# Causal multi-head attention with residual, layer norm and ternary linear layer

A Trainium2 kernel in raw Bass, and a series of changes to it. Each change is traced through the code, then its result is given.

The kernel runs attention for pairs of heads on 2 × 1024 tokens, with a first pair, a `Fori` loop and a last pair, each of four units of eight score tiles. The PE writes scores, transposes and projections to three PSUM buffers of two slots each, `scores`, `turned` and `ring`; ScalarE takes exponentials and high parts, VectorE takes row maxima, low parts, sums and norms, GpSimd builds constants and splits weights, and the sync queue issues every DMA. Attention operands are kept as a high and a low F32R part and multiplied in the three passes of `PASSES`. The order comes from hand-placed semaphores such as `scores_ready`, `max_ready`, `probs_ready`, `job_done` and `job_taken`, whose wait values are computed from the unit plans.

## The inputs

The reference program's inputs, by name, type and shape:

~~~text
L0_attn_x: float32 [2, 1024, 256]
L0_attn_W_Q: float32 [16, 128, 256]
L0_attn_W_K: float32 [16, 128, 256]
L0_attn_W_V: float32 [16, 128, 256]
L0_attn_W_O: float32 [16, 256, 128]
L0_ffn_weight: float32 [256, 256]
L0_ffn_bias: float32 [256]
L0_ffn_ln_gamma: float32 [256]
L0_ffn_ln_beta: float32 [256]
~~~

## The kernel

This version passes the check below.

~~~python
from contextlib import ExitStack
import concourse.bass as bass
from concourse import mybir
F32 = mybir.dt.float32
F32R = mybir.dt.float32r
BF16 = mybir.dt.bfloat16
ALU = mybir.AluOpType
ACT = mybir.ActivationFunctionType
AX_X = mybir.AxisListType.X
AX_XY = mybir.AxisListType.XY
P = 128
BANK = 512
WARM_UP = 48
LN_EPS = 1e-5
Q_EPS = 1e-5
MASKED = -1e30
HI, LO = 0, 1
PASSES = ((HI, LO), (LO, HI), (HI, HI))
NO_JOB = ("stats", "rstd", "norm", "inv", "wabs", "next", "turn", "pv_part")
NEXT, TURN = ("next", 0), ("turn", 0)
NO_SPLIT = ("o", "o_own", "wsum", "bw", "ff")
PROLOGUE = (
    ("stats", (0, 4)), ("rstd", (0, 4)), ("norm", (0, 4)), ("stats", (4, 4)), ("rstd", (4, 4)),
    ("x", (0, 4, 0)), ("x", (0, 4, 1)), ("norm", (4, 4)), ("stats", (8, 8)), ("qk0", 0), ("rstd", (8, 8)),
    ("qk0", 2),
)
UNIT = (
    (("qk", 0), NEXT),
    (("pv_part", 1), NEXT),
    (("pv", 1), ("o", 0), NEXT),
    (("qk", 2), NEXT),
    (("o", 1), ("qk", 1), NEXT),
    (NEXT, ("o", 2)),
    (("v", 0), ("qk", 3), NEXT, ("o", 3), ("v", 1)),
    (NEXT, ("pv", 0)),
)
UNIT_SCALAR = (
    (NEXT, ("qk", 0)),
    (NEXT,),
    (("pv", 1), NEXT, ("o", 0)),
    (("qk", 2), ("o", 1), NEXT),
    (("qk", 1), TURN, NEXT),
    (("o", 2), TURN, NEXT),
    (("v", 0), ("qk", 3), ("o", 3), NEXT, ("v", 1)),
    (("pv", 0), NEXT),
)
UNIT_VECTOR = (
    (NEXT, ("qk", 0)),
    (NEXT,),
    (("pv", 1), NEXT, ("o", 0)),
    (("qk", 2), NEXT, ("o", 1)),
    (NEXT, ("qk", 1)),
    (NEXT, ("o", 2)),
    (("v", 0), ("qk", 3), NEXT, ("o", 3), ("v", 1)),
    (NEXT, ("pv", 0)),
)
FIRST_UNIT = (
    (NEXT, ("x", (4, 4, 0)), ("x", (4, 4, 1))),
    (NEXT, ("norm", (8, 4)), ("qk0", 3), TURN, ("qk0", 1)),
    (NEXT, ("v0", 0), TURN, ("x", (8, 4, 0)), ("v0", 1), ("x", (8, 4, 1))),
    (("norm", (12, 4)), ("v0", 2), TURN, NEXT),
    (NEXT, ("x", (12, 4, 0)), ("v0", 3), TURN, ("x", (12, 4, 1)), ("pv", 0)),
    (("qk", 0), NEXT, ("qk", 2)),
    (("qk", 1), NEXT, ("qk", 3)),
    (("v", 0), NEXT, ("v", 1)),
)
LAST_BUT_ONE = (
    (NEXT, ("qk", 0), ("wabs", 0)),
    (NEXT, ("pv_part", 1)),
    (("pv", 1), NEXT, ("o", 0)),
    (("qk", 2), NEXT, ("o", 1), TURN, ("o", 2)),
    (("qk", 1), NEXT, ("o", 3)),
    (("wsum", 0), NEXT, ("stats", (0, 4)), ("qk", 3)),
    (NEXT, ("bw", 0), ("stats", (4, 4)), ("rstd", (0, 8)), ("norm", (0, 4))),
    (NEXT, ("pv", 0), ("xf", (0, 4, 0))),
)
LAST_UNIT = (
    (NEXT, ("xf", (0, 4, 1)), ("norm", (4, 4))),
    (("pv_part", 1), NEXT),
    (("pv", 1), NEXT, ("ff", 0), ("o", 0)),
    (NEXT, ("o", 1), ("o", 2), ("o", 3), ("ff", 1)),
    (NEXT, ("xf", (4, 4, 0)), ("xf", (4, 4, 1))),
    (NEXT, ("pv", 0), ("ff", 2)),
    (NEXT, ("inv", (0, 6)), ("o_own", 0), ("o_own", 1)),
    (NEXT, ("pv_q", 2), ("ff", 3), ("o_own", 2)),
)
EPILOGUE = (
    ("stats", (8, 6)), ("inv", (6, 2)), ("rstd", (8, 6)), ("pv_q", 3), ("norm", (8, 4)), ("xf", (8, 4, 0)),
    ("xf", (8, 4, 1)), ("norm", (12, 2)), ("o_own", 3), ("ff", 4), ("stats", (14, 2)), ("xf", (12, 2, 0)),
    ("xf", (12, 2, 1)), ("rstd", (14, 2)), ("norm", (14, 2)), ("ff", 5), ("ff", 6), ("xf", (14, 2, 0)),
    ("xf", (14, 2, 1)), ("ff", 7),
)
def jobs_in(items):
    return sum(kind not in NO_JOB for kind, _ in items)
def splits_in(items):
    return sum(kind not in NO_JOB + NO_SPLIT for kind, _ in items)
def in_full(slot):
    return slot if TURN in slot else slot + (TURN,)
def flat(unit):
    return [item for slot in unit for item in slot]
def attention_ffn(nc, x, wq, wk, wv, wo, wf, gamma, beta, bias, out):
    TOK, D = x.shape
    PAIRS = wq.shape[0]
    B = 2
    S = TOK // B
    E = P
    KD = D // P
    NT = TOK // P
    QT = S // P
    HALF = QT // 2
    UNITS = 2 * B
    LAST = PAIRS - 1
    SCALE = float(E) ** -0.5
    assert (D, E, QT, KD, S) == (256, P, 8, 2, 2 * BANK)
    x_v = x.rearrange("(n p) d -> p n d", p=P)
    out_v = out.rearrange("(n p) d -> p n d", p=P)
    def banks(t):
        return -(-(t + 1) // 4)
    GROUPS = sum(banks(t) for t in range(QT))
    def first_column(t):
        return P if t == BANK // P else 0
    def score_columns(t):
        return slice(first_column(t), first_column(t) + (t + 1) * P)
    def is_first(it):
        return isinstance(it, int) and it == 0
    def plan(it, k, unit=UNIT):
        if is_first(it) and k == 0:
            return FIRST_UNIT
        if isinstance(it, int) and it == LAST and k >= UNITS - 2:
            return (LAST_BUT_ONE, LAST_UNIT)[k - (UNITS - 2)]
        return unit
    def before(it, count):
        if is_first(it):
            return count(PROLOGUE)
        return it * (UNITS * count(flat(UNIT))) + (count(PROLOGUE) + count(flat(FIRST_UNIT)) - count(flat(UNIT)))
    def odd(it):
        return jobs_in(PROLOGUE) % 2 if is_first(it) else before(1, jobs_in) % 2
    for unit in (UNIT_SCALAR, UNIT_VECTOR):
        assert [i for i in flat(unit) if i[0] not in NO_JOB] == [i for i in flat(UNIT) if i[0] not in NO_JOB]
    assert UNITS * jobs_in(flat(UNIT)) % 2 == 0 and GROUPS % 2 == 0
    def job_at(it, k, item):
        n = 0
        for u in range(k + 1):
            for i in flat(plan(it, u)):
                n += i[0] not in NO_JOB
                if u == k and i == item:
                    return n
        raise AssertionError(item)
    def first_job(*item):
        items = list(PROLOGUE) + flat(FIRST_UNIT)
        return jobs_in(items[:items.index(item) + 1])
    with ExitStack() as ctx:
        def sb(name, shape, dt):
            return ctx.enter_context(nc.sbuf_tensor(name, shape, dt))
        def pb(name, shape, dt):
            return ctx.enter_context(nc.psum_tensor(name, shape, dt))
        def sem(name):
            return ctx.enter_context(nc.semaphore(name))
        scores = pb("scores", [P, 2, 2 * BANK], F32)
        turned = pb("turned", [P, 2, BANK], F32)
        ring = pb("ring", [P, 2, BANK], F32)
        xT = sb("xT", [P, 2, KD, TOK], F32R)
        qT = sb("qT", [P, 2, 2, S], F32R)
        kT = sb("kT", [P, 2, 2, S], F32R)
        v = sb("v", [P, B, 2, QT, 2 * E], F32R)
        pT0 = sb("pT0", [P, 2, HALF, BANK], F32R)
        pT1 = sb("pT1", [P, 2, QT, BANK], F32R)
        zT = sb("zT", [P, 2, S], F32R)
        acc = sb("acc", [P, NT, D], F32)
        probs = sb("probs", [P, 2, S], F32)
        norm = sb("norm", [P, 4, D], F32)
        wq_s = sb("wq_s", [P, 2, KD, 2 * E], F32R)
        wk_s = sb("wk_s", [P, 2, KD, 2 * E], F32R)
        wv_s = sb("wv_s", [P, 2, KD, 2 * E], F32R)
        wo_s = sb("wo_s", [P, 2, 2, D], F32R)
        wq_raw = sb("wq_raw", [P, KD, 2 * E], F32)
        wk_raw = sb("wk_raw", [P, KD, 2 * E], F32)
        wv_raw = sb("wv_raw", [P, KD, 2 * E], F32)
        wo_raw = wv_raw
        wf_s = sb("wf_s", [P, KD, D], F32R)
        bias_s = sb("bias_s", [P, D], F32)
        gamma_s = sb("gamma_s", [P, KD], F32)
        beta_s = sb("beta_s", [P, KD], F32)
        ident = sb("ident", [P, P], F32)
        ident_b = sb("ident_b", [P, P], BF16)
        mask = sb("mask", [P, P], BF16)
        one = sb("one", [P, 1], F32)
        zero = sb("zero", [P, 1], F32)
        eps = sb("eps", [P, 2], F32)
        negmax = sb("negmax", [P, 2], F32)
        rowsum = sb("rowsum", [P, 2, QT], F32)
        inv = sb("inv", [P, 2, QT], F32)
        stats = sb("stats", [P, NT, 6], F32)
        mv = sb("mv", [P, NT, 2], F32)
        std = sb("std", [P, NT], F32)
        rstd = sb("rstd", [P, NT], F32)
        wabs = sb("wabs", [P, 1], F32)
        thr = sb("thr", [P, 2], F32)
        unused = sb("unused", [P, 1], F32)
        wf_raw = wq_raw[:, :, 0:D]
        wf_neg = wk_raw[:, :, 0:D]
        x_in = [sem(f"x_in{g}") for g in range(4)]
        small_in = sem("small_in")
        wq_in, wk_in, wv_in, wo_in, wf_in = sem("wq_in"), sem("wk_in"), sem("wv_in"), sem("wo_in"), sem("wf_in")
        wq_ready, wk_ready, wv_ready, wo_ready = sem("wq_ready"), sem("wk_ready"), sem("wv_ready"), sem("wo_ready")
        hi_done = sem("hi_done")
        const_ready = sem("const_ready")
        dve_const = sem("dve_const")
        scores_ready = sem("scores_ready")
        max_ready = sem("max_ready")
        probs_ready = sem("probs_ready")
        turned_ready = sem("turned_ready")
        phi_ready = sem("phi_ready")
        plo_ready = sem("plo_ready")
        job_done = sem("job_done")
        jhi_ready = sem("jhi_ready")
        job_taken = sem("job_taken")
        inv_ready = sem("inv_ready")
        ln_step = sem("ln_step")
        std_ready = sem("std_ready")
        norm_ready = sem("norm_ready")
        wabs_ready = sem("wabs_ready")
        tern_step = sem("tern_step")
        wf_ready = sem("wf_ready")
        resid_ready = sem("resid_ready")
        stored = sem("stored")
        def f32(ap):
            return ap.bitcast(F32)
        ffn_job = {}
        n = before(LAST, jobs_in)
        for item in [i for k in range(UNITS) for i in flat(plan(LAST, k))] + list(EPILOGUE):
            n += item[0] not in NO_JOB
            if item[0] == "ff":
                ffn_job[item[1]] = n
        block = ctx.enter_context(nc.Block())
        @block.sync
        def _(sp):
            weights = ((wv_raw, wv, wv_in, wo_ready, 0), (wq_raw, wq, wq_in, wq_ready, 0),
                       (wk_raw, wk, wk_in, wk_ready, 0), (wo_raw, wo, wo_in, wv_ready, 1))
            wq_load, wk_load, wv_load = weights[1], weights[2], weights[0]
            for g, (dst, src, s, _, _) in enumerate((wq_load, wk_load, wv_load)):
                sp.dma_start(acc[:, 4 * g:4 * g + 4, :], x_v[:, 4 * g:4 * g + 4, :]).then_inc(x_in[g], 16)
                sp.dma_start(dst[:, :, :], src[0]).then_inc(s, 16)
            sp.dma_start(acc[:, 12:16, :], x_v[:, 12:16, :]).then_inc(x_in[3], 16)
            sp.dma_start(bias_s[:, :], bias.partition_broadcast(P)).then_inc(small_in, 16)
            sp.dma_start(gamma_s[:, :], gamma).then_inc(small_in, 16)
            sp.dma_start(beta_s[:, :], beta).then_inc(small_in, 16)
            sp.wait_ge(wv_ready, 1)
            sp.dma_start(wo_raw[:, :, :], wo[0]).then_inc(wo_in, 16)
            with sp.Fori(1, PAIRS) as it:
                for dst, src, s, split, more in weights:
                    sp.wait_ge(split, it + more)
                    sp.dma_start(dst[:, :, :], src[bass.ds(it, 1)].rearrange("a p k n -> p (a k) n")).then_inc(s, 16)
            sp.wait_ge(wq_ready, PAIRS)
            sp.dma_start(wf_raw, wf).then_inc(wf_in, 16)
            for c, jobs in ffn_job.items():
                sp.wait_ge(job_taken, jobs)
                tiles = slice(2 * c, 2 * c + 2)
                sp.dma_start(out_v[:, tiles, :], acc[:, tiles, :]).then_inc(stored, 16)
            sp.wait_ge(stored, 16 * (NT // 2))
        @block.gpsimd
        def _(pool):
            pool.memset(zero[:, :], 0.0).then_inc(const_ready, 1)
            pool.memset(ident[:, :], 0.0).then_inc(const_ready, 1)
            pool.memset(mask[:, :], 0.0).then_inc(const_ready, 1)
            pool.wait_ge(const_ready, 3)
            pool.affine_select(out=ident[:, :], in_=ident[:, :], compare_op=ALU.not_equal, fill=1.0, base=0,
                               pattern=[[-1, P]], channel_multiplier=1).then_inc(const_ready, 1)
            pool.affine_select(out=mask[:, :], in_=mask[:, :], compare_op=ALU.is_ge, fill=MASKED, base=0,
                               pattern=[[-1, P]], channel_multiplier=1).then_inc(const_ready, 1)
            pool.wait_ge(const_ready, 4)
            pool.tensor_copy(ident_b[:, :], ident[:, :]).then_inc(const_ready, 1)
            def split(raw, parts, loaded, ready, it, n):
                pool.wait_ge(loaded, it * 16 + 16)
                pool.tensor_tensor(parts[:, HI], raw[:, :, :], zero[:, :].unsqueeze(2).broadcast_to(raw.shape),
                                   ALU.add).then_inc(hi_done, 1)
                pool.wait_ge(hi_done, n + 1)
                pool.tensor_tensor(parts[:, LO], raw[:, :, :], f32(parts[:, HI]), ALU.subtract).then_inc(ready, 1)
            split(wq_raw, wq_s, wq_in, wq_ready, 0, 0)
            split(wk_raw, wk_s, wk_in, wk_ready, 0, 1)
            split(wv_raw, wv_s, wv_in, wv_ready, 0, 2)
            def pair(it, last):
                jobs = before(it, jobs_in)
                if not is_first(it):
                    pool.wait_ge(job_done, jobs + job_at(it, 0, ("o", 3)))
                split(wo_raw, wo_s, wo_in, wo_ready, it, it * 4 + 3)
                if not last:
                    pool.wait_ge(job_done, jobs + job_at(it, 1, ("v", 1)))
                    split(wv_raw, wv_s, wv_in, wv_ready, it + 1, it * 4 + 4)
                    pool.wait_ge(job_done, jobs + job_at(it, 2, ("qk", 1)))
                    split(wq_raw, wq_s, wq_in, wq_ready, it + 1, it * 4 + 5)
                    pool.wait_ge(job_done, jobs + job_at(it, 2, ("qk", 3)))
                    split(wk_raw, wk_s, wk_in, wk_ready, it + 1, it * 4 + 6)
            pair(0, False)
            with pool.Fori(1, LAST) as it:
                pair(it, False)
            pair(LAST, True)
            pool.wait_ge(job_taken, before(LAST, jobs_in) + job_at(LAST, UNITS - 2, ("bw", 0)))
            for n in range(NT):
                pool.wait_ge(norm_ready, NT + n + 1)
                pool.tensor_tensor(acc[:, n, :], acc[:, n, :], bias_s[:, :], ALU.add).then_inc(resid_ready, 1)
        @block.tensor
        def _(pe):
            def turn_norm(first, n, kd, before, dst):
                pe.wait_ge(norm_ready, before + first + n)
                for j in range(n):
                    mm = pe.transpose(dst[:, j * P:(j + 1) * P], norm[:, (first + j) % 4, kd * P:(kd + 1) * P], ident[:, :])
                return mm
            def project_qk(part, k, dst):
                w_s = wq_s if part < 2 else wk_s
                b, hh, c = k // 2, k % 2, part % 2
                cols = slice(b * S + c * BANK, b * S + (c + 1) * BANK)
                for i, (kd, (a, m)) in enumerate([(kd, p) for kd in range(KD) for p in PASSES]):
                    mm = pe.matmul(dst, w_s[:, a, kd, hh * E:(hh + 1) * E], xT[:, m, kd, cols],
                                   start=(i == 0), stop=(i == 3 * KD - 1))
                return mm
            def project_v(c, b, dst):
                for j in range(2):
                    tok = b * S + (2 * c + j) * P
                    for i, (kd, (a, m)) in enumerate([(kd, p) for kd in range(KD) for p in PASSES]):
                        mm = pe.matmul(dst[:, j * 2 * E:(j + 1) * 2 * E], xT[:, a, kd, tok:tok + P], wv_s[:, m, kd, :],
                                       start=(j == 0 and i == 0), stop=(i == 3 * KD - 1), skip_group_check=True)
                return mm
            def weighted_v(half, k, dst, keys):
                b, hh = k // 2, k % 2
                pT = pT1 if half else pT0
                n_keys = HALF * (half + 1)
                for j in keys:
                    lo = min(max(0, j - half * HALF) * P, BANK - 2 * P)
                    for i, (a, m) in enumerate(PASSES):
                        mm = pe.matmul(dst[:, lo:BANK], v[:, b, a, j, hh * E:(hh + 1) * E], pT[:, m, j, lo:BANK],
                                       start=(j == 0 and i == 0), stop=(j == n_keys - 1 and i == 2))
                return mm
            def weighted_v_tiles(c, k, dst):
                q = (2 * c - HALF) * P
                n_keys = 2 * c + 2
                for j in range(n_keys):
                    for i, (a, m) in enumerate(PASSES):
                        mm = pe.matmul(dst[:, 0:2 * P], v[:, k // 2, a, j, (k % 2) * E:(k % 2 + 1) * E],
                                       pT1[:, m, j, q:q + 2 * P], start=(j == 0 and i == 0), stop=(j == n_keys - 1 and i == 2))
                return mm
            def project_o(c, hh, dst):
                for j in range(2):
                    tok = (2 * c + j) * P
                    for i, (a, m) in enumerate(PASSES):
                        mm = pe.matmul(dst[:, j * D:(j + 1) * D], zT[:, a, tok:tok + P], wo_s[:, m, hh, :],
                                       start=(j == 0 and i == 0), stop=(i == 2), skip_group_check=True)
                return mm
            def project_ffn(c, dst):
                for j in range(2):
                    tok = (2 * c + j) * P
                    for i, (kd, a) in enumerate([(kd, a) for kd in range(KD) for a in (LO, HI)]):
                        mm = pe.matmul(dst[:, j * D:(j + 1) * D], xT[:, a, kd, tok:tok + P], wf_s[:, kd, :],
                                       start=(j == 0 and i == 0), stop=(i == 3), skip_group_check=True)
                return mm
            def score_tile(k, t):
                par = k % 2
                first = first_column(t)
                width = max(2, t + 1) * P
                for c in sorted({0, BANK - first}):
                    n = min(BANK - first, width) if c == 0 else width - c
                    if n <= 0:
                        continue
                    diagonal = c <= t * P < c + n
                    for i, (a, m) in enumerate(PASSES):
                        mm = pe.matmul(scores[:, t % 2, first + c:first + c + n], qT[:, par, a, t * P:(t + 1) * P],
                                       kT[:, par, m, c:c + n], start=(i == 0), stop=(i == 2 and not diagonal))
                    if diagonal:
                        own = scores[:, t % 2, first + t * P:first + (t + 1) * P]
                        mm = pe.matmul(own, ident_b[:, :], mask[:, :], start=False, stop=True)
                mm.then_inc(scores_ready, 1)
            def turn_tile(t, g, g0):
                for n in range(banks(t)):
                    if not isinstance(g0, int) or g0 + g + n >= 2:
                        pe.wait_ge(plo_ready, g0 + (g + n - 1))
                    for j in range(4 * n, min(4 * n + 4, t + 1)):
                        mm = pe.transpose(turned[:, (g + n) % 2, (j % 4) * P:(j % 4 + 1) * P],
                                          probs[:, t % 2, j * P:(j + 1) * P], ident[:, :])
                    mm.then_inc(turned_ready, 1)
            def run(item, n, jobs, parity, it, k, groups):
                kind, arg = item
                if kind in NO_JOB and kind != "pv_part":
                    return n
                dst = ring[:, (parity + n) % 2, :]
                if (kind, arg) == ("pv", 1):
                    pass
                elif not isinstance(jobs, int) or jobs + n >= 2:
                    pe.wait_ge(job_taken, jobs + (n - 1))
                if kind == "x":
                    mm = turn_norm(*arg, 0, dst)
                elif kind == "xf":
                    mm = turn_norm(*arg, NT, dst)
                elif kind == "qk0":
                    pe.wait_ge(job_taken, first_job("x", (4 * (arg % 2), 4, KD - 1)))
                    pe.wait_ge(wk_ready if arg >= 2 else wq_ready, 1)
                    mm = project_qk(arg, 0, dst)
                elif kind == "qk":
                    if k == UNITS - 1 and arg in (0, 2):
                        pe.wait_ge(wk_ready if arg else wq_ready, it + 2)
                    mm = project_qk(arg, (k + 1) % UNITS, dst)
                elif kind == "v0":
                    pe.wait_ge(job_taken, first_job("x", (4 * (arg // 2), 4, KD - 1)))
                    pe.wait_ge(wv_ready, 1)
                    mm = project_v(arg, 0, dst)
                elif kind == "v":
                    if is_first(it) and k < 2 and arg == 0:
                        pe.wait_ge(job_taken, first_job("x", (8 + 4 * k, 4, KD - 1)))
                    if k == 2 and arg == 0:
                        pe.wait_ge(wv_ready, it + 2)
                    mm = project_v(arg + 2 * (k % 2), (k // 2 + 1) % 2, dst)
                elif kind == "pv" and arg == 0:
                    pe.wait_ge(plo_ready, groups + (k * GROUPS + HALF))
                    if is_first(it) and k == 0:
                        pe.wait_ge(job_taken, first_job("v0", 1))
                    mm = weighted_v(0, k, dst, range(HALF))
                elif kind == "pv_part":
                    pe.wait_ge(plo_ready, groups + (k * GROUPS - 1))
                    if is_first(it) and k == 1:
                        pe.wait_ge(job_taken, first_job("v0", 3))
                    weighted_v(1, (k - 1) % UNITS, dst, range(HALF))
                    return n
                elif kind == "pv":
                    pe.wait_ge(plo_ready, groups + k * GROUPS)
                    mm = weighted_v(1, (k - 1) % UNITS, dst, range(HALF, QT))
                elif kind == "pv_q":
                    pe.wait_ge(plo_ready, groups + (UNITS - 1) * GROUPS + sum(banks(t) for t in range(2 * arg + 2)))
                    mm = weighted_v_tiles(arg, UNITS - 1, dst)
                elif kind == "o":
                    if k == 1 and arg == 0:
                        pe.wait_ge(wo_ready, it + 1)
                    if arg == 0 and k > 0:
                        pe.wait_ge(job_taken, jobs + job_at(it, k - 1, ("pv", 0)))
                    elif arg == 0:
                        pe.wait_ge(job_taken, jobs - (jobs_in(flat(UNIT)) - job_at(1, 0, ("pv", 0))))
                    elif arg == 2:
                        pe.wait_ge(job_taken, jobs + job_at(it, k, ("pv", 1)))
                    mm = project_o(arg, (k - 1) % 2, dst)
                elif kind == "o_own":
                    pe.wait_ge(job_taken, z_jobs[arg])
                    mm = project_o(arg, (UNITS - 1) % 2, dst)
                elif kind == "wsum":
                    pe.wait_ge(wabs_ready, 1)
                    mm = pe.matmul(dst[:, 0:1], one[:, :].broadcast_to([P, P]), wabs[:, :], start=True, stop=True)
                elif kind == "bw":
                    pe.wait_ge(wf_ready, 1)
                    pe.wait_ge(small_in, 48)
                    for kd in range(KD):
                        mm = pe.matmul(dst[:, 0:D], beta_s[:, kd:kd + 1].broadcast_to([P, P]), f32(wf_s[:, kd, :]),
                                       start=(kd == 0), stop=(kd == KD - 1))
                else:
                    pe.wait_ge(job_taken, xf_jobs[arg])
                    mm = project_ffn(arg, dst)
                mm.then_inc(job_done, 1)
                if kind == "xf":
                    for c in range(arg[0] // 2, (arg[0] + arg[1]) // 2):
                        xf_jobs[c] = jobs + n + 1
                elif kind == "pv" and arg == 0:
                    z_jobs[0] = z_jobs[1] = jobs + n + 1
                elif kind == "pv_q":
                    z_jobs[arg] = jobs + n + 1
                return n + 1
            z_jobs, xf_jobs = {}, {}
            pe.wait_ge(const_ready, 6)
            for _ in range(WARM_UP):
                pe.matmul(scores[:, 1, 0:P], ident_b[:, :], mask[:, :], start=True, stop=True)
            n = 0
            for item in PROLOGUE:
                n = run(item, n, 0, 0, 0, None, 0)
            pe.wait_ge(job_taken, max(first_job("qk0", 0), first_job("qk0", 2)))
            score_tile(0, 0)
            def pair(it, last):
                jobs, groups, tiles = before(it, jobs_in), it * (UNITS * GROUPS), it * (UNITS * QT)
                n, g = 0, 0
                for k in range(UNITS):
                    for t, slot in enumerate(plan(it, k)):
                        for item in in_full(slot):
                            if item == TURN:
                                pe.wait_ge(probs_ready, tiles + (k * QT + t + 1))
                                turn_tile(t, g, groups)
                            elif item != NEXT:
                                n = run(item, n, jobs, odd(it), it, k, groups)
                            elif t < QT - 1:
                                if is_first(it) and k == 0 and t + 1 == HALF:
                                    pe.wait_ge(job_taken, max(first_job("qk0", 1), first_job("qk0", 3)))
                                score_tile(k, t + 1)
                            elif not last or k < UNITS - 1:
                                pe.wait_ge(job_taken, jobs + job_at(it, k, ("qk", 3)))
                                score_tile((k + 1) % UNITS, 0)
                        g += banks(t)
                return jobs, n
            pair(0, False)
            with pe.Fori(1, LAST) as it:
                pair(it, False)
            jobs, n = pair(LAST, True)
            for item in EPILOGUE:
                n = run(item, n, jobs, odd(LAST), LAST, UNITS, LAST * UNITS * GROUPS)
        @block.scalar
        def _(act):
            def exp_tile(k, t, tile):
                act.wait_ge(max_ready, tile + 1)
                act.activation(probs[:, t % 2, 0:(t + 1) * P], scores[:, t % 2, score_columns(t)], ACT.Exp,
                               bias=negmax[:, t % 2:t % 2 + 1],
                               accum_out=rowsum[:, k % 2, t:t + 1]).then_inc(probs_ready, 1)
            def turned_hi(t, g, g0):
                pT = pT1 if t >= HALF else pT0
                q = (t % HALF) * P
                for n in range(banks(t)):
                    act.wait_ge(turned_ready, g0 + (g + n + 1))
                    w = min(4, t + 1 - 4 * n)
                    act.activation(pT[:, HI, 4 * n:4 * n + w, q:q + P],
                                   turned[:, (g + n) % 2, 0:w * P].rearrange("p (j q) -> p j q", q=P),
                                   ACT.Copy).then_inc(phi_ready, 1)
            lns = [0]
            def run(item, n, jobs, parity, k):
                kind, arg = item
                if kind in NO_JOB:
                    if kind == "stats":
                        lns[0] += 2
                    elif kind == "rstd":
                        f, m = arg
                        act.wait_ge(ln_step, lns[0])
                        variance = mv[:, f:f + m, 1]
                        if k is None:
                            ins = act.activation(std[:, f:f + m], variance, ACT.Sqrt, bias=eps[:, 0:1])
                        else:
                            ins = act.activation(std[:, f:f + m], variance, ACT.Sqrt, bias=eps[:, 1:2],
                                                 scale=1.0 + LN_EPS)
                        ins.then_inc(std_ready, 1)
                        lns[0] += 1
                    return n
                if kind in NO_SPLIT:
                    return n + 1
                src, scale = ring[:, (parity + n) % 2, :], 1.0
                if kind in ("x", "xf"):
                    f, m, kd = arg
                    dst = xT[:, HI, kd, f * P:(f + m) * P]
                    src = src[:, 0:m * P]
                    if kind == "xf":
                        scale = gamma_s[:, kd:kd + 1]
                elif kind in ("qk0", "qk"):
                    k_next = 0 if kind == "qk0" else (k + 1) % 2
                    dst = (qT if arg < 2 else kT)[:, k_next, HI, (arg % 2) * BANK:(arg % 2 + 1) * BANK]
                    scale = SCALE if arg < 2 else 1.0
                elif kind in ("v0", "v"):
                    c, b = (arg, 0) if kind == "v0" else (arg + 2 * (k % 2), (k // 2 + 1) % 2)
                    dst = v[:, b, HI, 2 * c:2 * c + 2, :].rearrange("p a n -> p (a n)")
                elif kind == "pv_q":
                    dst, src = zT[:, HI, arg * 2 * P:(arg + 1) * 2 * P], src[:, 0:2 * P]
                else:
                    dst = zT[:, HI, arg * BANK:(arg + 1) * BANK]
                act.wait_ge(job_done, jobs + (n + 1))
                act.activation(dst, src, ACT.Copy, scale=scale).then_inc(jhi_ready, 1)
                return n + 1
            act.wait_ge(dve_const, 1)
            act.activation(unused[:, :], eps[:, 0:1], ACT.Sqrt, bias=eps[:, 0:1])
            pro = 0
            for item in PROLOGUE:
                pro = run(item, pro, 0, 0, None)
            exp_tile(0, 0, 0)
            def pair(it, last):
                jobs, groups, tiles = before(it, jobs_in), it * (UNITS * GROUPS), it * (UNITS * QT)
                n, g = 0, 0
                for k in range(UNITS):
                    for t, slot in enumerate(plan(it, k, UNIT_SCALAR)):
                        for item in in_full(slot):
                            if item == TURN:
                                turned_hi(t, g, groups)
                            elif item != NEXT:
                                n = run(item, n, jobs, odd(it), k)
                            elif t < QT - 1:
                                exp_tile(k, t + 1, tiles + (k * QT + t + 1))
                            elif not last or k < UNITS - 1:
                                exp_tile((k + 1) % UNITS, 0, tiles + (k + 1) * QT)
                        g += banks(t)
                return jobs, n
            pair(0, False)
            with act.Fori(1, LAST) as it:
                pair(it, False)
            jobs, n = pair(LAST, True)
            for item in EPILOGUE:
                n = run(item, n, jobs, odd(LAST), UNITS)
        @block.vector
        def _(dve):
            dve.memset(eps[:, 0:1], LN_EPS)
            dve.memset(eps[:, 1:2], LN_EPS * LN_EPS).then_inc(dve_const, 1)
            for a in (HI, LO):
                dve.memset(f32(pT1[:, a, HALF + 1, 0:P]), 0.0)
                dve.memset(f32(pT0[:, a, HALF - 1, BANK - 2 * P:BANK - P]), 0.0)
                dve.memset(f32(pT1[:, a, QT - 1, BANK - 2 * P:BANK - P]), 0.0)
            dve.memset(one[:, :], 1.0)
            def max_tile(t, tile):
                dve.wait_ge(scores_ready, tile + 1)
                dve.tensor_reduce(negmax[:, t % 2:t % 2 + 1], scores[:, t % 2, score_columns(t)], AX_X, ALU.max,
                                  negate=True).then_inc(max_ready, 1)
            def invert_sums(k, units):
                dve.wait_ge(probs_ready, units * QT)
                dve.reciprocal(inv[:, k % 2, :], rowsum[:, k % 2, :]).then_inc(inv_ready, 1)
            def turned_lo(t, g, g0):
                pT = pT1 if t >= HALF else pT0
                q = (t % HALF) * P
                for n in range(banks(t)):
                    dve.wait_ge(phi_ready, g0 + (g + n + 1))
                    w = min(4, t + 1 - 4 * n)
                    dve.tensor_tensor(pT[:, LO, 4 * n:4 * n + w, q:q + P],
                                      turned[:, (g + n) % 2, 0:w * P].rearrange("p (j q) -> p j q", q=P),
                                      f32(pT[:, HI, 4 * n:4 * n + w, q:q + P]), ALU.subtract).then_inc(plo_ready, 1)
            def add_o(c, k, src):
                for j in range(2):
                    t = 2 * c + j
                    tile = acc[:, (k // 2) * QT + t, :]
                    last = dve.scalar_tensor_tensor(out=tile, in0=src[:, j * D:(j + 1) * D],
                                                    scalar=inv[:, k % 2, t:t + 1], in1=tile,
                                                    op0=ALU.mult, op1=ALU.add)
                return last
            def ternary_threshold(src):
                return dve.tensor_scalar(thr[:, 0:1], src[:, 0:1], 0.5 / (D * D), 0.5 * Q_EPS, ALU.mult, ALU.add)
            def ternary_weight():
                dve.tensor_scalar(thr[:, 1:2], thr[:, 0:1], -1.0, None, ALU.mult).then_inc(tern_step, 1)
                dve.wait_ge(tern_step, 1)
                dve.tensor_scalar(wf_neg, wf_raw, thr[:, 1:2], None, ALU.is_lt).then_inc(tern_step, 1)
                dve.wait_ge(tern_step, 2)
                dve.scalar_tensor_tensor(out=wf_s[:, :, :], in0=wf_raw, scalar=thr[:, 0:1], in1=wf_neg,
                                         op0=ALU.is_gt, op1=ALU.subtract).then_inc(wf_ready, 1)
            lns = [0]
            stds = [0]
            def layernorm_item(kind, arg):
                f, m = arg
                if kind == "stats":
                    for t in range(f, f + m):
                        last = dve.bn_stats(stats[:, t, :], acc[:, t, :])
                    last.then_inc(ln_step, 1)
                    dve.wait_ge(ln_step, lns[0] + 1)
                    for t in range(f, f + m):
                        last = dve.bn_aggr(mv[:, t, :], stats[:, t, :])
                    last.then_inc(ln_step, 1)
                    lns[0] += 2
                elif kind == "rstd":
                    stds[0] += 1
                    dve.wait_ge(std_ready, stds[0])
                    dve.reciprocal(rstd[:, f:f + m], std[:, f:f + m]).then_inc(ln_step, 1)
                    lns[0] += 1
                    dve.wait_ge(ln_step, lns[0])
                else:
                    for t in range(f, f + m):
                        dve.tensor_scalar(norm[:, t % 4, :], acc[:, t, :], mv[:, t, 0:1], rstd[:, t:t + 1],
                                          ALU.subtract, ALU.mult).then_inc(norm_ready, 1)
            def run(item, n, s, jobs, splits, parity, it, k):
                kind, arg = item
                if kind == "wabs":
                    dve.wait_ge(wf_in, 16)
                    dve.tensor_reduce(wabs[:, :], wf_raw, AX_XY, ALU.add, apply_absolute_value=True).then_inc(wabs_ready, 1)
                    return n, s
                if kind == "pv_part":
                    return n, s
                if kind == "inv":
                    f, m = arg
                    dve.wait_ge(probs_ready, (PAIRS * UNITS - 1) * QT + f + m)
                    dve.reciprocal(inv[:, (UNITS - 1) % 2, f:f + m], rowsum[:, (UNITS - 1) % 2, f:f + m]).then_inc(inv_ready, 1)
                    invs[0] += 1
                    dve.wait_ge(inv_ready, invs[0])
                    return n, s
                if kind in NO_JOB:
                    if kind == "stats" and k is not None:
                        dve.wait_ge(job_taken, jobs + n)
                    layernorm_item(kind, arg)
                    return n, s
                src = ring[:, (parity + n) % 2, :]
                if kind in NO_SPLIT:
                    if kind == "o" and arg == 0:
                        dve.wait_ge(inv_ready, it * UNITS + k)
                    dve.wait_ge(job_done, jobs + (n + 1))
                    if kind == "o":
                        add_o(arg, (k - 1) % UNITS, src).then_inc(job_taken, 1)
                    elif kind == "o_own":
                        add_o(arg, UNITS - 1, src).then_inc(job_taken, 1)
                    elif kind == "wsum":
                        ternary_threshold(src).then_inc(job_taken, 1)
                        dve.wait_ge(job_taken, jobs + (n + 1))
                        ternary_weight()
                    elif kind == "bw":
                        dve.wait_ge(small_in, 48)
                        dve.tensor_tensor(bias_s[:, :], src[:, 0:D], bias_s[:, :], ALU.add).then_inc(job_taken, 1)
                    else:
                        tiles = acc[:, 2 * arg:2 * arg + 2, :].rearrange("p n d -> p (n d)")
                        dve.wait_ge(resid_ready, 2 * arg + 2)
                        dve.tensor_tensor(tiles, src, tiles, ALU.add).then_inc(job_taken, 1)
                    return n + 1, s
                scale = None
                if kind in ("x", "xf"):
                    f, m, kd = arg
                    hi, lo = (xT[:, a, kd, f * P:(f + m) * P] for a in (HI, LO))
                    src = src[:, 0:m * P]
                    if kind == "xf":
                        scale = gamma_s[:, kd:kd + 1]
                elif kind in ("qk0", "qk"):
                    k_next = 0 if kind == "qk0" else (k + 1) % 2
                    hi, lo = ((qT if arg < 2 else kT)[:, k_next, a, (arg % 2) * BANK:(arg % 2 + 1) * BANK] for a in (HI, LO))
                    scale = SCALE if arg < 2 else None
                elif kind in ("v0", "v"):
                    c, b = (arg, 0) if kind == "v0" else (arg + 2 * (k % 2), (k // 2 + 1) % 2)
                    hi, lo = (v[:, b, a, 2 * c:2 * c + 2, :].rearrange("p a n -> p (a n)") for a in (HI, LO))
                elif kind == "pv_q":
                    hi, lo = (zT[:, a, arg * 2 * P:(arg + 1) * 2 * P] for a in (HI, LO))
                    src = src[:, 0:2 * P]
                else:
                    hi, lo = (zT[:, a, arg * BANK:(arg + 1) * BANK] for a in (HI, LO))
                dve.wait_ge(jhi_ready, splits + (s + 1))
                if scale is None:
                    ins = dve.tensor_tensor(lo, src, f32(hi), ALU.subtract)
                else:
                    ins = dve.scalar_tensor_tensor(out=lo, in0=src, scalar=scale, in1=f32(hi),
                                                   op0=ALU.mult, op1=ALU.subtract)
                ins.then_inc(job_taken, 1)
                return n + 1, s + 1
            invs = [PAIRS * UNITS - 1]
            n, s = 0, 0
            for item in PROLOGUE:
                if item[0] == "stats":
                    f, m = item[1]
                    for g in range(f // 4, (f + m) // 4):
                        dve.wait_ge(x_in[g], 16)
                n, s = run(item, n, s, 0, 0, 0, 0, None)
            max_tile(0, 0)
            def pair(it, last):
                jobs, splits = before(it, jobs_in), before(it, splits_in)
                groups, tiles = it * (UNITS * GROUPS), it * (UNITS * QT)
                n, s, g = 0, 0, 0
                for k in range(UNITS):
                    for t, slot in enumerate(plan(it, k, UNIT_VECTOR)):
                        if t == 0 and (k > 0 or not is_first(it)):
                            invert_sums((k - 1) % UNITS, it * UNITS + k)
                        for item in in_full(slot):
                            if item == TURN:
                                turned_lo(t, g, groups)
                            elif item != NEXT:
                                n, s = run(item, n, s, jobs, splits, odd(it), it, k)
                            elif t < QT - 1:
                                max_tile(t + 1, tiles + (k * QT + t + 1))
                            elif not last or k < UNITS - 1:
                                max_tile(0, tiles + (k + 1) * QT)
                        g += banks(t)
                return jobs, splits, n, s
            pair(0, False)
            with dve.Fori(1, LAST) as it:
                pair(it, False)
            jobs, splits, n, s = pair(LAST, True)
            for item in EPILOGUE:
                n, s = run(item, n, s, jobs, splits, odd(LAST), LAST, UNITS)
_INS = ("x", "wq", "wk", "wv", "wo", "wf", "gamma", "beta", "bias")
def kernel(L0_attn_x, L0_attn_W_Q, L0_attn_W_K, L0_attn_W_V, L0_attn_W_O, L0_ffn_weight, L0_ffn_bias,
           L0_ffn_ln_gamma, L0_ffn_ln_beta):
    import numpy as np
    import concourse.bacc as bacc
    from concourse.bass_utils import run_bass_kernel_spmd as run
    B, S, D = L0_attn_x.shape
    H, E, _ = L0_attn_W_Q.shape
    def in_weight(w):
        return np.ascontiguousarray(np.asarray(w).reshape(H // 2, 2, E, D // P, P).transpose(0, 4, 3, 1, 2)
                                    .reshape(H // 2, P, D // P, 2 * E))
    host = {
        "x": np.asarray(L0_attn_x).reshape(B * S, D),
        "wq": in_weight(L0_attn_W_Q),
        "wk": in_weight(L0_attn_W_K),
        "wv": in_weight(L0_attn_W_V),
        "wo": np.ascontiguousarray(np.asarray(L0_attn_W_O).reshape(H // 2, 2, D, E).transpose(0, 3, 1, 2)),
        "wf": np.ascontiguousarray(np.asarray(L0_ffn_weight).reshape(D, D // P, P).transpose(2, 1, 0)),
        "gamma": np.ascontiguousarray(np.asarray(L0_ffn_ln_gamma).reshape(D // P, P).T),
        "beta": np.ascontiguousarray(np.asarray(L0_ffn_ln_beta).reshape(D // P, P).T),
        "bias": np.asarray(L0_ffn_bias),
    }
    nc = bacc.Bacc("TRN2", target_bir_lowering=False, num_devices=1)
    args = [nc.dram_tensor(f"in_{n}", host[n].shape, mybir.dt.from_np(host[n].dtype), kind="ExternalInput").ap()
            for n in _INS]
    out = nc.dram_tensor("out", (B * S, D), F32, kind="ExternalOutput").ap()
    attention_ffn(nc, *args, out)
    r = run(nc, [{f"in_{n}": host[n] for n in _INS}], core_ids=[0])
    return r.results[0]["out"].reshape(B, S, D)
~~~

## The check

Each version is built for the chip and then run in the instruction-level simulator with its race detector on. The run must end, and the outputs must be finite and agree with the reference within bounds. A version can fail by a data race (a PSUM bank conflict among them), a semaphore race, a deadlock, NaN or inf, wrong values, a read of memory that it has not written, or a refusal by the build. The simulator fills memory that was never written with NaN and refuses most reads of bytes that still belong to an earlier tile.

## Change 1, to the kernel above

~~~diff
--- before.py
+++ after.py
@@ -183,7 +183,8 @@
         beta_s = sb("beta_s", [P, KD], F32)
         ident = sb("ident", [P, P], F32)
         ident_b = sb("ident_b", [P, P], BF16)
-        mask = sb("mask", [P, P], BF16)
+        mask = sb("mask", [P, P], F32R)
+        ident_r = sb("ident_r", [P, P], F32R)
         one = sb("one", [P, 1], F32)
         zero = sb("zero", [P, 1], F32)
         eps = sb("eps", [P, 2], F32)
@@ -262,14 +263,15 @@
         def _(pool):
             pool.memset(zero[:, :], 0.0).then_inc(const_ready, 1)
             pool.memset(ident[:, :], 0.0).then_inc(const_ready, 1)
-            pool.memset(mask[:, :], 0.0).then_inc(const_ready, 1)
+            pool.memset(f32(mask[:, :]), 0.0).then_inc(const_ready, 1)
             pool.wait_ge(const_ready, 3)
             pool.affine_select(out=ident[:, :], in_=ident[:, :], compare_op=ALU.not_equal, fill=1.0, base=0,
                                pattern=[[-1, P]], channel_multiplier=1).then_inc(const_ready, 1)
-            pool.affine_select(out=mask[:, :], in_=mask[:, :], compare_op=ALU.is_ge, fill=MASKED, base=0,
+            pool.affine_select(out=mask[:, :], in_=f32(mask[:, :]), compare_op=ALU.is_ge, fill=MASKED, base=0,
                                pattern=[[-1, P]], channel_multiplier=1).then_inc(const_ready, 1)
             pool.wait_ge(const_ready, 4)
             pool.tensor_copy(ident_b[:, :], ident[:, :]).then_inc(const_ready, 1)
+            pool.tensor_copy(ident_r[:, :], ident[:, :]).then_inc(const_ready, 1)
             def split(raw, parts, loaded, ready, it, n):
                 pool.wait_ge(loaded, it * 16 + 16)
                 pool.tensor_tensor(parts[:, HI], raw[:, :, :], zero[:, :].unsqueeze(2).broadcast_to(raw.shape),
@@ -367,7 +369,7 @@
                                        kT[:, par, m, c:c + n], start=(i == 0), stop=(i == 2 and not diagonal))
                     if diagonal:
                         own = scores[:, t % 2, first + t * P:first + (t + 1) * P]
-                        mm = pe.matmul(own, ident_b[:, :], mask[:, :], start=False, stop=True)
+                        mm = pe.matmul(own, ident_r[:, :], mask[:, :], start=False, stop=True)
                 mm.then_inc(scores_ready, 1)
             def turn_tile(t, g, g0):
                 for n in range(banks(t)):
@@ -460,9 +462,9 @@
                     z_jobs[arg] = jobs + n + 1
                 return n + 1
             z_jobs, xf_jobs = {}, {}
-            pe.wait_ge(const_ready, 6)
+            pe.wait_ge(const_ready, 7)
             for _ in range(WARM_UP):
-                pe.matmul(scores[:, 1, 0:P], ident_b[:, :], mask[:, :], start=True, stop=True)
+                pe.matmul(scores[:, 1, 0:P], ident_b[:, :], ident_b[:, :], start=True, stop=True)
             n = 0
             for item in PROLOGUE:
                 n = run(item, n, 0, 0, 0, None, 0)
@@ -768,7 +770,7 @@
         "beta": np.ascontiguousarray(np.asarray(L0_ffn_ln_beta).reshape(D // P, P).T),
         "bias": np.asarray(L0_ffn_bias),
     }
-    nc = bacc.Bacc("TRN2", target_bir_lowering=False, num_devices=1)
+    nc = bacc.Bacc("TRN2", target_bir_lowering=False, num_devices=1, dynamic_dma_scratch_size=1024)
     args = [nc.dram_tensor(f"in_{n}", host[n].shape, mybir.dt.from_np(host[n].dtype), kind="ExternalInput").ap()
             for n in _INS]
     out = nc.dram_tensor("out", (B * S, D), F32, kind="ExternalOutput").ap()
~~~

The causal mask and a new identity, `ident_r`, become F32R operands of the diagonal matmul in `score_tile`, the warm-up matmul uses `ident_b` on both sides, and `dynamic_dma_scratch_size=1024` is set. Two things are to be checked: whether `const_ready` at 7 covers every write to `mask`, `ident_b` and `ident_r`, and whether the F32R mask product adds `MASKED` correctly to the open group in `scores`.

`const_ready` gets three increments from the memsets of `zero`, `ident` and `f32(mask[:, :])`, two from the `affine_select` calls and one from each `tensor_copy`: 3 + 2 + 2 = 7. `pe.wait_ge(const_ready, 7)` opens only when all of them have completed, and it stands before the warm-up. The copies read `ident` behind `pool.wait_ge(const_ready, 4)`. By the Trainium skill's page "GPSIMD Engine Reference", each core finishes its share of one instruction before the next, so the fourth increment is that of `ident`. The first place holds.

In the chunk with the diagonal, the first pass writes every column with `start=True`, and the three passes leave the group open. `own` is P of those columns in the same bank; for t = 4 it is columns 640 to 768 of a chunk at 512 to 768. The `start=False` matmul therefore adds.

Both its operands are F32R. Each output sums one product with 1.0 and 127 products with 0.0, and `MASKED` is finite, so `mask` is added to F32R precision: 0.0 up to the query, about -1e30 beyond it. The exponential there is 0.

Verdict: it passes the check.

Result: the version passed the check.

## Change 2, to the kernel above

~~~diff
--- before.py
+++ after.py
@@ -14,6 +14,7 @@
 LN_EPS = 1e-5
 Q_EPS = 1e-5
 MASKED = -1e30
+FAR = 3e38
 HI, LO = 0, 1
 PASSES = ((HI, LO), (LO, HI), (HI, HI))
 NO_JOB = ("stats", "rstd", "norm", "inv", "wabs", "next", "turn", "pv_part")
@@ -183,7 +184,7 @@
         beta_s = sb("beta_s", [P, KD], F32)
         ident = sb("ident", [P, P], F32)
         ident_b = sb("ident_b", [P, P], BF16)
-        mask = sb("mask", [P, P], BF16)
+        mask = sb("mask", [P, S], BF16)
         one = sb("one", [P, 1], F32)
         zero = sb("zero", [P, 1], F32)
         eps = sb("eps", [P, 2], F32)
@@ -197,6 +198,7 @@
         wabs = sb("wabs", [P, 1], F32)
         thr = sb("thr", [P, 2], F32)
         unused = sb("unused", [P, 1], F32)
+        tick = sb("tick", [P, 2], F32)
         wf_raw = wq_raw[:, :, 0:D]
         wf_neg = wk_raw[:, :, 0:D]
         x_in = [sem(f"x_in{g}") for g in range(4)]
@@ -266,7 +268,8 @@
             pool.wait_ge(const_ready, 3)
             pool.affine_select(out=ident[:, :], in_=ident[:, :], compare_op=ALU.not_equal, fill=1.0, base=0,
                                pattern=[[-1, P]], channel_multiplier=1).then_inc(const_ready, 1)
-            pool.affine_select(out=mask[:, :], in_=mask[:, :], compare_op=ALU.is_ge, fill=MASKED, base=0,
+            own = mask[:, S - P:S]
+            pool.affine_select(out=own, in_=own, compare_op=ALU.is_ge, fill=MASKED, base=0,
                                pattern=[[-1, P]], channel_multiplier=1).then_inc(const_ready, 1)
             pool.wait_ge(const_ready, 4)
             pool.tensor_copy(ident_b[:, :], ident[:, :]).then_inc(const_ready, 1)
@@ -361,13 +364,9 @@
                     n = min(BANK - first, width) if c == 0 else width - c
                     if n <= 0:
                         continue
-                    diagonal = c <= t * P < c + n
                     for i, (a, m) in enumerate(PASSES):
                         mm = pe.matmul(scores[:, t % 2, first + c:first + c + n], qT[:, par, a, t * P:(t + 1) * P],
-                                       kT[:, par, m, c:c + n], start=(i == 0), stop=(i == 2 and not diagonal))
-                    if diagonal:
-                        own = scores[:, t % 2, first + t * P:first + (t + 1) * P]
-                        mm = pe.matmul(own, ident_b[:, :], mask[:, :], start=False, stop=True)
+                                       kT[:, par, m, c:c + n], start=(i == 0), stop=(i == 2))
                 mm.then_inc(scores_ready, 1)
             def turn_tile(t, g, g0):
                 for n in range(banks(t)):
@@ -462,7 +461,7 @@
             z_jobs, xf_jobs = {}, {}
             pe.wait_ge(const_ready, 6)
             for _ in range(WARM_UP):
-                pe.matmul(scores[:, 1, 0:P], ident_b[:, :], mask[:, :], start=True, stop=True)
+                pe.matmul(scores[:, 1, 0:P], ident_b[:, :], ident_b[:, :], start=True, stop=True)
             n = 0
             for item in PROLOGUE:
                 n = run(item, n, 0, 0, 0, None, 0)
@@ -499,7 +498,7 @@
             def exp_tile(k, t, tile):
                 act.wait_ge(max_ready, tile + 1)
                 act.activation(probs[:, t % 2, 0:(t + 1) * P], scores[:, t % 2, score_columns(t)], ACT.Exp,
-                               bias=negmax[:, t % 2:t % 2 + 1],
+                               bias=negmax[:, t % 2:t % 2 + 1], scale=-1.0,
                                accum_out=rowsum[:, k % 2, t:t + 1]).then_inc(probs_ready, 1)
             def turned_hi(t, g, g0):
                 pT = pT1 if t >= HALF else pT0
@@ -589,9 +588,14 @@
                 dve.memset(f32(pT1[:, a, QT - 1, BANK - 2 * P:BANK - P]), 0.0)
             dve.memset(one[:, :], 1.0)
             def max_tile(t, tile):
+                if isinstance(tile, int) and tile == 0:
+                    dve.wait_ge(const_ready, 6)
                 dve.wait_ge(scores_ready, tile + 1)
-                dve.tensor_reduce(negmax[:, t % 2:t % 2 + 1], scores[:, t % 2, score_columns(t)], AX_X, ALU.max,
-                                  negate=True).then_inc(max_ready, 1)
+                dve.memset(tick[:, t % 2:t % 2 + 1], 0.0)
+                tile_scores = scores[:, t % 2, score_columns(t)]
+                dve.tensor_tensor_reduce(out=tile_scores, in0=tile_scores, in1=mask[:, S - (t + 1) * P:S], scale=-1.0,
+                                         scalar=FAR, op0=ALU.add, op1=ALU.min,
+                                         accum_out=negmax[:, t % 2:t % 2 + 1]).then_inc(max_ready, 1)
             def invert_sums(k, units):
                 dve.wait_ge(probs_ready, units * QT)
                 dve.reciprocal(inv[:, k % 2, :], rowsum[:, k % 2, :]).then_inc(inv_ready, 1)
@@ -768,7 +772,7 @@
         "beta": np.ascontiguousarray(np.asarray(L0_ffn_ln_beta).reshape(D // P, P).T),
         "bias": np.asarray(L0_ffn_bias),
     }
-    nc = bacc.Bacc("TRN2", target_bir_lowering=False, num_devices=1)
+    nc = bacc.Bacc("TRN2", target_bir_lowering=False, num_devices=1, dynamic_dma_scratch_size=1024)
     args = [nc.dram_tensor(f"in_{n}", host[n].shape, mybir.dt.from_np(host[n].dtype), kind="ExternalInput").ap()
             for n in _INS]
     out = nc.dram_tensor("out", (B * S, D), F32, kind="ExternalOutput").ap()
~~~

Causal masking moves from a PE matmul to an in-place `tensor_tensor_reduce` in `max_tile`, with a wider `mask`, `scale=-1.0` in `exp_tile`, and a smaller DMA scratch. Two things are to be checked: whether the negated masked scores, `negmax` and the `exp_tile` scale combine into score minus row maximum, and whether the in-place write to `scores` is ordered against the PE's and ScalarE's accesses.

`max_tile` adds `mask` to the scores, multiplies by `scale=-1.0` and takes the minimum from `FAR`. So `scores` holds -(s + m) and `negmax` holds -max(s + m). `exp_tile` computes exp(-1.0 · in + bias), which is exp(s + m - max). A masked column holds about 1e30, below 3e38 and finite, and its exponential is 0. The slice `mask[:, S - (t + 1) * P:S]` has the tile's (t + 1)P columns: zeros, then the triangle over the diagonal block. `dve.wait_ge(const_ready, 6)` covers the six Pool writes.

For the in-place write, `scores_ready` rides on the tile's last matmul, and matmuls complete in order. `exp_tile` waits on `max_ready`, which the reduce itself increments. The PE writes `scores[:, t % 2]` again only for tile t + 2, after the turn of tile t has waited on `probs_ready`; the column of `tick` reused two tiles later has the same chain behind it.

Each half of `scores` is two whole banks, so neighbouring tiles share none. With a scratch of 1024 bytes instead of 16 KiB, the 1792 further bytes of `mask` fit.

Verdict: it passes the check.

Result: the version passed the check.

## Change 3, to the kernel above

~~~diff
--- before.py
+++ after.py
@@ -183,7 +183,7 @@
         beta_s = sb("beta_s", [P, KD], F32)
         ident = sb("ident", [P, P], F32)
         ident_b = sb("ident_b", [P, P], BF16)
-        mask = sb("mask", [P, P], BF16)
+        mask = sb("mask", [P, S], BF16)
         one = sb("one", [P, 1], F32)
         zero = sb("zero", [P, 1], F32)
         eps = sb("eps", [P, 2], F32)
~~~

The `mask` buffer is widened from `[P, P]` to `[P, S]`, and every use of it stays as it was. Two things are to be checked: whether all `sbuf_tensor` allocations, with the wider `mask`, fit in a partition beside the default DMA scratch, and whether each `mask[:, :]` operand matches the `[[-1, P]]` pattern of `affine_select` and the P-column output of its matmuls.

The `sbuf_tensor` calls are served in program order, and S is 1024. Per partition, `xT` to `bias_s` take 209920 B, `gamma_s` and `beta_s` 16, `ident` 512 and `ident_b` 256. A BF16 `mask` of S columns takes 2048 B where P columns took 256, which brings the sum to 212752 B, and `one` makes it 212756.

The Trainium skill's page "SBUF — State Buffer" gives 224 KiB per partition, less 16 KiB of DMA-descriptor scratch: about 208 KiB. That leaves at most about 200 B. From `zero` to `unused` the list still asks for 804 B (`stats` alone 384), before any rounding up of sizes. The space runs out in these small tensors that start with `zero = sb("zero", [P, 1], F32)`.

The operands hold a second fault. `mask[:, :]` is now 1024 columns against the 128 positions of `pattern=[[-1, P]]`, and the matmuls would stream 1024 columns into outputs of P columns. The allocations stand before `nc.Block()`, so the build stops there before any of these instructions is created.

Verdict: the build refuses it.

Result: the version was refused by the build.

~~~text
AssertionError: ran out of SBUF while allocating tensor zero (dt.float32[128, 1]); need 4B, have 28B (base=229316, top=229344)
  line 775, in kernel: attention_ffn(nc, *args, out)
  line 188, in attention_ffn: zero = sb("zero", [P, 1], F32)
  line 154, in sb: return ctx.enter_context(nc.sbuf_tensor(name, shape, dt))
~~~

## Change 4, on top of change 2

~~~diff
--- before.py
+++ after.py
@@ -498,7 +498,7 @@
             def exp_tile(k, t, tile):
                 act.wait_ge(max_ready, tile + 1)
                 act.activation(probs[:, t % 2, 0:(t + 1) * P], scores[:, t % 2, score_columns(t)], ACT.Exp,
-                               bias=negmax[:, t % 2:t % 2 + 1], scale=-1.0,
+                               bias=negmax[:, t % 2:t % 2 + 1],
                                accum_out=rowsum[:, k % 2, t:t + 1]).then_inc(probs_ready, 1)
             def turned_hi(t, g, g0):
                 pT = pT1 if t >= HALF else pT0
~~~

The `scale=-1.0` argument is removed from the Exp activation in `exp_tile`, so the activation reads `scores` with the default scale. Two things are to be checked: whether the sign of the values that `max_tile` leaves in `scores` agrees with the bias `negmax`, and whether masked columns reach the exponential as large negative numbers, so that `probs` and `rowsum` stay finite.

In `max_tile` the reduce writes its result back with `scale=-1.0`, so `scores` holds -(s + m), where s is the score and m the entry of `mask`. The accumulator takes the minimum of these values, so `negmax` is -max(s + m). With the default scale of 1.0, `exp_tile` forms exp(-(s + m) - max). The data is negated, while the bias was made for data that is not. The signs disagree.

For a masked column m is `MASKED` = -1e30, so the value left in `scores` is about +1e30. It reaches the Exp with its positive sign, and exp of 1e30 overflows fp32 to infinity. This is met in the very first call, `exp_tile(0, 0, 0)`. That tile is the 128 × 128 diagonal block, where row p has 127 - p masked columns, so every row but the last gets infinities.

`probs` takes them directly and `rowsum` through `accum_out`. The unmasked columns are wrong too, exp(-s - max) instead of exp(s - max), but those are finite for scores of ordinary size; the infinities appear in the same activation and end it.

Verdict: it produces NaN or inf.

Result: the version produced NaN or inf.

~~~text
NonfiniteError: dt.float32@scores_set:[[2048, 128], [1, 128]]_acted has 8128 nonfinite elements, 49.609375%
~~~

## Change 5, on top of change 2

~~~diff
--- before.py
+++ after.py
@@ -772,7 +772,7 @@
         "beta": np.ascontiguousarray(np.asarray(L0_ffn_ln_beta).reshape(D // P, P).T),
         "bias": np.asarray(L0_ffn_bias),
     }
-    nc = bacc.Bacc("TRN2", target_bir_lowering=False, num_devices=1, dynamic_dma_scratch_size=1024)
+    nc = bacc.Bacc("TRN2", target_bir_lowering=False, num_devices=1)
     args = [nc.dram_tensor(f"in_{n}", host[n].shape, mybir.dt.from_np(host[n].dtype), kind="ExternalInput").ap()
             for n in _INS]
     out = nc.dram_tensor("out", (B * S, D), F32, kind="ExternalOutput").ap()
~~~

The `dynamic_dma_scratch_size=1024` argument is dropped from the `bacc.Bacc` call, which returns the DMA scratch to its default size. Two things are to be checked: whether all `sbuf_tensor` allocations, including `mask` at `[P, S]` and `tick`, fit in a partition beside the default scratch, and whether the `dma_start` calls in `block.sync` work independently of the scratch size.

The version it starts from has `mask` as BF16 of S = 1024 columns, 2048 B per partition, and a further `tick` of 8 B. In the order of the `sb` calls, `xT` to `bias_s` take 209920 B, `gamma_s` and `beta_s` 16, `ident` 512, `ident_b` 256, `mask` 2048 and `one` 4: 212756 B.

Without the argument the scratch is the usual 16 KiB. The Trainium skill's page "SBUF — State Buffer" counts 224 KiB of active bytes per partition and subtracts those 16 KiB, so about 208 KiB are left for tensors. After `one` at most about 200 B remain, while `zero` to `tick` ask for another 812 B, 384 of them for `stats`, even with no rounding up. The allocation breaks off in the run of small tensors that opens with `zero`.

The DMAs do not depend on the scratch. Every `dma_start` is issued in `block.sync`, where descriptors are generated in hardware with no ring in SBUF, and GpSimd issues none. So the reserved bytes serve no transfer here, yet they are taken from the space, and the tensors do not fit.

Verdict: the build refuses it.

Result: the version was refused by the build.

~~~text
AssertionError: ran out of SBUF while allocating tensor zero (dt.float32[128, 1]); need 4B, have 28B (base=229316, top=229344)
  line 779, in kernel: attention_ffn(nc, *args, out)
  line 189, in attention_ffn: zero = sb("zero", [P, 1], F32)
  line 155, in sb: return ctx.enter_context(nc.sbuf_tensor(name, shape, dt))
~~~

## Change 6, on top of change 1

~~~diff
--- before.py
+++ after.py
@@ -263,7 +263,7 @@
         def _(pool):
             pool.memset(zero[:, :], 0.0).then_inc(const_ready, 1)
             pool.memset(ident[:, :], 0.0).then_inc(const_ready, 1)
-            pool.memset(f32(mask[:, :]), 0.0).then_inc(const_ready, 1)
+            pool.memset(norm[:, 0, 0:P], 0.0).then_inc(const_ready, 1)
             pool.wait_ge(const_ready, 3)
             pool.affine_select(out=ident[:, :], in_=ident[:, :], compare_op=ALU.not_equal, fill=1.0, base=0,
                                pattern=[[-1, P]], channel_multiplier=1).then_inc(const_ready, 1)
~~~

The third GpSimd memset now zeroes `norm[:, 0, 0:P]` instead of `mask`, while the `affine_select` that builds `mask` still reads `f32(mask[:, :])`. Two things are to be checked: whether the bytes of `mask` have been written before `affine_select` reads them, and whether the memset of `norm` is ordered by a semaphore before VectorE's writes to `norm` in `layernorm_item`.

Before the `affine_select` that builds `mask`, the Pool queue holds three memsets, now of `zero`, `ident` and `norm[:, 0, 0:P]`. They still bring `const_ready` to 3, so `pool.wait_ge(const_ready, 3)` passes. The count says nothing about which buffer was zeroed: the removed memset was the only write to `mask` ahead of this point, and no DMA or other engine writes it. The `affine_select` then takes `f32(mask[:, :])` as its input, 128 columns that nobody has written. Where p - j is not negative it keeps that input, so the lower triangle would be taken from unwritten bytes.

`norm` carries a second fault. VectorE's first `norm` item in `PROLOGUE` writes slot 0, behind `x_in[0]`, `ln_step` and `std_ready`. None of these depends on `const_ready`, so the Pool memset and that write are unordered.

The read of `mask` is met first. It follows only three short memsets and the `affine_select` of `ident` on Pool, while VectorE's write stands behind a DMA of 512 KiB, the statistics and a square root. The kernel stops at the read of `mask`.

Verdict: it reads memory that it has not written, or goes out of bounds.

Result: the version read memory that it had not written, or went out of bounds.

~~~text
RuntimeError: Attempt to read data for sbuf tensor mask (id: 29) accessed memory that's uninitialized
~~~

## Change 7, on top of change 1

~~~diff
--- before.py
+++ after.py
@@ -267,7 +267,7 @@
             pool.wait_ge(const_ready, 3)
             pool.affine_select(out=ident[:, :], in_=ident[:, :], compare_op=ALU.not_equal, fill=1.0, base=0,
                                pattern=[[-1, P]], channel_multiplier=1).then_inc(const_ready, 1)
-            pool.affine_select(out=mask[:, :], in_=f32(mask[:, :]), compare_op=ALU.is_ge, fill=MASKED, base=0,
+            pool.affine_select(out=mask[:, :], in_=norm[:, 0, 0:P], compare_op=ALU.is_ge, fill=MASKED, base=0,
                                pattern=[[-1, P]], channel_multiplier=1).then_inc(const_ready, 1)
             pool.wait_ge(const_ready, 4)
             pool.tensor_copy(ident_b[:, :], ident[:, :]).then_inc(const_ready, 1)
~~~

The `affine_select` that builds `mask` now reads its input from `norm[:, 0, 0:P]` instead of from `mask`, which is still zeroed by the memset. Two things are to be checked: whether `norm[:, 0, 0:P]` holds written zeros when `affine_select` reads it, and whether that read is ordered by a semaphore against VectorE's writes to `norm` in `layernorm_item`.

`norm` is a `sb` allocation of `[P, 4, D]`, and the only line that writes it is the `dve.tensor_scalar(norm[:, t % 4, :], ...)` in `layernorm_item`. Pool's three memsets fill `zero`, `ident` and `mask`; none of them touches `norm`. `pool.wait_ge(const_ready, 3)` counts just those three. The `affine_select` then reads `norm[:, 0, 0:P]`.

VectorE's first write there is the item `("norm", (0, 4))` of `PROLOGUE`. Ahead of it stand the wait on `x_in[0]` for a DMA of 512 KiB, `bn_stats` and `bn_aggr`, ScalarE's square root and a reciprocal. Pool gets to its read after three short memsets and the `affine_select` of `ident`, so the bytes are still unwritten. Where p - j is not negative the input is kept, and the zeros that `mask` received in its own memset are overwritten with whatever `norm` holds.

The order between the two engines is a second fault. Before this read Pool waits on no semaphore of VectorE, and VectorE's write waits on nothing that Pool increments, so read and write are unordered. The read comes first in time, and it is the read of unwritten `norm` that stops the kernel.

Verdict: it reads memory that it has not written, or goes out of bounds.

Result: the version read memory that it had not written, or went out of bounds.

~~~text
RuntimeError: Attempt to read data for sbuf tensor norm (id: 15) accessed memory that's uninitialized
~~~

## Change 8, on top of change 1

~~~diff
--- before.py
+++ after.py
@@ -263,7 +263,7 @@
         def _(pool):
             pool.memset(zero[:, :], 0.0).then_inc(const_ready, 1)
             pool.memset(ident[:, :], 0.0).then_inc(const_ready, 1)
-            pool.memset(f32(mask[:, :]), 0.0).then_inc(const_ready, 1)
+            pool.memset(mask[:, :], 0.0).then_inc(const_ready, 1)
             pool.wait_ge(const_ready, 3)
             pool.affine_select(out=ident[:, :], in_=ident[:, :], compare_op=ALU.not_equal, fill=1.0, base=0,
                                pattern=[[-1, P]], channel_multiplier=1).then_inc(const_ready, 1)
~~~

The GpSimd memset that zeroes `mask` now writes the F32R tensor directly instead of through the `f32` view. Two things are to be checked: whether `memset` on GpSimd accepts an F32R output in the build, and whether the bytes it leaves read as 0.0 through the `f32(mask[:, :])` input of the following `affine_select`.

`mask` is declared as `sb("mask", [P, P], F32R)`, so `mask[:, :]` hands `memset` an F32R output. In the version it starts from, every memset of an F32R buffer goes through the helper `f32`, which is `ap.bitcast(F32)`: the one for `mask` on Pool, and the three lines in VectorE's loop over `(HI, LO)` that fill parts of `pT1` and `pT0`. The arithmetic instructions, in contrast, write F32R outputs directly, as `affine_select` does to `mask` and `tensor_tensor` to `parts[:, HI]`. The difference lies in the instruction: MEMSET fills memory with a constant and has no F32R form. The changed line asks for one, and the build refuses the kernel at `pool.memset(mask[:, :], 0.0)`.

The bytes are no obstacle. Zero has all bits clear as F32 and as F32R, so `f32(mask[:, :])` would read 0.0 in the `affine_select`. The memset still increments `const_ready` once, so the waits for 3, 4 and 7 keep their counts.

The dtype of the output alone decides, and it is settled while Pool's instructions are being created, before anything runs.

Verdict: the build refuses it.

Result: the version was refused by the build.

~~~text
AssertionError: memset: ap has dtype dt.float32r, which MEMSET cannot write (the compiler back end fails NEFF generation with NCC_IXCG864, an ISA check); memset a float32 bitcast of the access pattern instead, ap.bitcast(dt.float32), which fills it with the constant's float32 bits (a float32r matmul truncates the low 12 mantissa bits of whatever the tile holds)
  line 777, in kernel: attention_ffn(nc, *args, out)
  line 262, in attention_ffn: @block.gpsimd
  line 266, in _: pool.memset(mask[:, :], 0.0).then_inc(const_ready, 1)
~~~
